# A change to a kernel

A Trainium2 kernel in raw Bass. Each change is traced through the code before it is run; then its result is given, and at the end why.

## The inputs

From the reference program:

~~~python
kernel_name = 'mk_flamingo_gated_d1_seqx_r8_08b214'
~~~

The reference program's inputs, by name, type and shape:

~~~text
x: float32 [1, 1024, 128]
ctx_1024: float32 [1, 6404, 128]
mask_Bx1xS2_ik0: int32 [1, 1, 6404]
g_xattn: float32 [1]
g_ffn: float32 [1]
L0_xattn_Wq: float32 [128, 128]
L0_xattn_bq: float32 [128]
L0_xattn_Wk: float32 [128, 128]
L0_xattn_bk: float32 [128]
L0_xattn_Wv: float32 [128, 128]
L0_xattn_bv: float32 [128]
L0_xattn_Wo: float32 [128, 128]
L0_xattn_bo: float32 [128]
L0_ffn_attn_norm_w: float32 [128]
L0_ffn_ffn_norm_w: float32 [128]
L0_ffn_qkv_w: float32 [128, 1536]
L0_ffn_qkv_b: float32 [1536]
L0_ffn_proj_w: float32 [1024, 128]
L0_ffn_proj_b: float32 [128]
L0_ffn_attn_sink: float32 [16]
L0_ffn_gate_w: float32 [128, 32]
L0_ffn_gate_b: float32 [32]
L0_ffn_W_up: float32 [32, 128, 256]
L0_ffn_W_down: float32 [32, 128, 128]
~~~

## The kernel

This version passes the check below. Parts that the changes do not touch are left out, as marked.

~~~python
from contextlib import ExitStack
import numpy as np
import concourse.bass as bass
from concourse import mybir
F32 = mybir.dt.float32
F32R = mybir.dt.float32r
BF16 = mybir.dt.bfloat16
I32 = mybir.dt.int32
U32 = mybir.dt.uint32
ALU = mybir.AluOpType
ACT = mybir.ActivationFunctionType
X = mybir.AxisListType.X
P = 128
S = 1024
D = 128
NT = S // P
SK = 6404
KC = 126
# ... lines 19 to 32 left out
NB = S // QB
QT = QB // P
NG = H // 4
HF = 16
KV = 4
DH = 64
# ... lines 39 to 63 left out
class Chain:
    def __init__(self, engine, sem):
        self.engine, self.sem, self.count = engine, sem, 0
    def __call__(self, instruction):
        self.count += 1
        instruction.then_inc(self.sem, 1)
        self.engine.wait_ge(self.sem, self.count)
def build(nc, a, out):
    with ExitStack() as root:
        sb_of, sem_of = {}, {}
        def sb(name, shape, dt=F32, ctx=root):
            return ctx.enter_context(nc.sbuf_tensor(name, shape, dt))
        def sem(name):
            return root.enter_context(nc.semaphore(name))
        ps = root.enter_context(nc.psum_tensor("ps", [P, 8, 512], F32))
        const = sb("const", [P, C_END])
        ident = const[:, C_ID:C_ID + P]
        x0 = sb("x0", [P, NT, D])
        x1 = sb("x1", [P, NT, D])
        stats = sb("stats", [P, NT, 6])
        mv = sb("mv", [P, NT, 2])
        st = sb("st", [P, 8, NT])
        gates = sb("gates", [P, 2])
        tanhs = sb("tanhs", [P, 2])
        k_dram = nc.dram_tensor("k_scratch", [NCE + 1, P, NP, KC], BF16).ap()
        v_dram = nc.dram_tensor("v_scratch", [NCE + 1, KC, H * (DK + 1)], F32).ap()
# ... lines 90 to 96 stand in the diff
        cs = sb("cs", [P, S])
        sinks = sb("sinks", [P, HF])
        wp = sb("wp", [P, HF * DH // P, D])
        bp = sb("bp", [P, D])
        norm2 = sb("norm2", [P, D])
        wg = sb("wg", [P, NE])
        bg = sb("bg", [P, NE])
        w_raw = sb("w_raw", [P, EB, 2 * FF + D])
        zeros = sb("zeros", [P, 512], BF16)
        in5, cs_in, sink_in, in7 = (sem(n) for n in ("in5", "cs_in", "sink_in", "in7"))
        expert_in = [sem(f"expert_in{n}") for n in range(EB)]
# ... lines 108 to 112 left out
        def moments(own, src, tiles):
            for t in tiles:
                last = nc.vector.bn_stats(stats[:, t, :], src[:, t, :])
            own(last)
            for t in tiles:
                last = nc.vector.bn_aggr(mv[:, t, :], stats[:, t, :])
            own(last)
        def layer_norm(own, root_is_ready, var_is_ready, src, dst):
            moments(own, src, range(NT))
            nc.vector.tensor_scalar(st[:, 2, :], mv[:, :, 1], EPS, None, ALU.add).then_inc(var_is_ready, 1)
            nc.vector.wait_ge(*root_is_ready)
            own(nc.vector.reciprocal(st[:, 4, :], st[:, 3, :]))
            for t in range(NT):
                last = nc.vector.tensor_scalar(dst[:, t, :], src[:, t, :], mv[:, t, 0:1], st[:, 4, t:t + 1],
                                               ALU.subtract, ALU.mult)
            own(last)
        def rms_scale(own, root_is_ready, src, dst, weight, done):
            nc.vector.wait_ge(*root_is_ready)
            own(nc.vector.reciprocal(st[:, 5, :], st[:, 3, :]))
            for t in range(NT):
                last = nc.vector.scalar_tensor_tensor(dst[:, t, :], src[:, t, :], st[:, 5, t:t + 1], weight[:, :],
                                                      ALU.mult, ALU.mult)
                if t % 4 == 3:
                    last.then_inc(done, 1)
        with ExitStack() as cross:
            q_all = sb("q_all", [P, 2, NP, S], BF16, cross)
# ... lines 139 to 151 left out
            qp = sb("qp", [P, 3, S], BF16, cross)
            qext = sb("qext", [EXT, S], BF16, cross)
            w_in, bk_in_ready, bk_ready, q_zero, q_written, q_loaded = (
                sem(n) for n in ("wkv_in", "bk_in_ready", "bk_ready", "q_zero", "q_written", "q_loaded"))
            chunk_in = [sem(f"chunk_in{n}") for n in range(2)]
            valid_in = [sem(f"valid_in{n}") for n in range(2)]
# ... lines 158 to 165 left out
            with ExitStack() as ph:
                xn = sb("xn", [P, NT, D], F32, ph)
                xT = sb("xT", [P, S], F32, ph)
                qf = sb("qf", [P, S], F32, ph)
                qr = sb("qr", [P, S], F32, ph)
# ... lines 171 to 176 left out
                consts_in, x_in, wq_in, mask_in, late_in = (sem(n) for n in
                                                             ("consts_in", "x_in", "wq_in", "mask_in", "late_in"))
                dve_own1, var_ready1, root_ready1, xn_ready, flag_ready, pos_ready = (
                    sem(n) for n in ("dve_own1", "var_ready1", "root_ready1", "xn_ready", "flag_ready", "pos_ready"))
                xt_in_psum, xt_ready, q_in_psum, q_parts_ready, tanh_ready, list_ready, q_ready = (
                    sem(n) for n in ("xt_in_psum", "xt_ready", "q_in_psum", "q_parts_ready", "tanh_ready",
                                     "list_ready", "q_ready"))
                q_high, q_mid, bk_step, ext_ready = (sem(n) for n in ("q_high", "q_mid", "bk_step", "ext_ready"))
# ... lines 185 to 188 left out
                def _(pool):
                    nc.gpsimd.memset(qext[:, :], 0.0)
                    nc.gpsimd.memset(bk[:, :, :].rearrange("p n r -> p (n r)").bitcast(F32), 0.0)
                    nc.gpsimd.memset(rows_m[:, :, :], 0.0).then_inc(ext_ready, 1)
                    pool.wait_ge(ext_ready, 1)
                    nc.gpsimd.memset(qext[0:3, :], 1.0).then_inc(ext_ready, 1)
                    for n, col in enumerate((C_BA, C_BB)):
                        pool.wait_ge(bk_step, 3 * n + 1)
                        nc.gpsimd.tensor_scalar(bk_sub[:, :, :], bk_high[:, :, :], const[0:5, col:col + 1], None,
                                                ALU.mult).then_inc(bk_step, 1)
                        pool.wait_ge(bk_step, 3 * n + 2)
                        nc.gpsimd.tensor_tensor((bk_in, bk)[n][0:5, :, :], bk_in[:, :, :], bk_sub[:, :, :], ALU.add
                                                ).then_inc((bk_step, bk_ready)[n], 1)
                    nc.gpsimd.memset(q_all[:, :, :, :].rearrange("p h n s -> p (h n s)").bitcast(F32), 0.0
                                     ).then_inc(q_zero, 1)
                @block.sync
                def _(sp):
# ... lines 206 to 223 left out
                    for half in range(2):
# ... lines 225 to 229 left out
                        sp.dma_start(q_dram[r:r + EXT, :, :],
                                     qext[:, :].unsqueeze(1).broadcast_to([EXT, NP, S])).then_inc(q_written, 16)
                @block.vector
                def _(dve):
# ... lines 234 to 248 left out
                    own(nc.vector.tensor_scalar(onehot[:, :], const[0:NC, C_IOTA:C_IOTA + NC],
                                                fl[:, 3:4], fl[:, 2:3], ALU.is_equal, ALU.mult))
# ... lines 251 to 255 left out
                    own(nc.vector.tensor_scalar(chunk_list[0:1, NCE + 1:NCE + 2], ps[0:1, 3, 0:1], -1.0, None,
                                                ALU.add))
# ... lines 258 to 262 left out
                    for n in range(2):
                        dve.wait_ge(q_in_psum, n + 1)
                        own(nc.vector.tensor_scalar(qf[:, 512 * n:512 * n + 512], ps[:, 6 + n, :], bq[:, 0:1],
                                                    float(DK) ** -0.5, ALU.add, ALU.mult))
                        nc.vector.engine_nop().then_inc(q_ready, 1)
                    for n in range(2):
                        r = slice(512 * n, 512 * n + 512)
                        dve.wait_ge(q_high, n + 1)
                        nc.vector.tensor_tensor(qr[:, r], qf[:, r], qp[:, 0, r], ALU.subtract).then_inc(q_ready, 1)
                    for n in range(2):
                        r = slice(512 * n, 512 * n + 512)
                        dve.wait_ge(q_mid, n + 1)
                        nc.vector.tensor_tensor(qp[:, 2, r], qr[:, r], qp[:, 1, r], ALU.subtract
                                                ).then_inc(q_parts_ready, 1)
                @block.scalar
                def _(act):
                    act.wait_ge(var_ready1, 1)
                    nc.scalar.activation(st[:, 3, :], st[:, 2, :], ACT.Sqrt).then_inc(root_ready1, 1)
                    act.wait_ge(bk_in_ready, 16)
                    act.wait_ge(consts_in, 16)
                    nc.scalar.copy(bk_high[:, :, :], bk_in[:, :, :]).then_inc(bk_step, 1)
                    act.wait_ge(bk_step, 3)
                    nc.scalar.copy(bk_high[:, :, :], bk_in[:, :, :]).then_inc(bk_step, 1)
                    for n in range(2):
                        act.wait_ge(q_ready, n + 1)
                        nc.scalar.copy(qp[:, 0, 512 * n:512 * n + 512], qf[:, 512 * n:512 * n + 512]
                                       ).then_inc(q_high, 1)
                    for n in range(2):
                        act.wait_ge(q_ready, n + 3)
                        nc.scalar.copy(qp[:, 1, 512 * n:512 * n + 512], qr[:, 512 * n:512 * n + 512]
                                       ).then_inc(q_mid, 1)
                    act.wait_ge(late_in, 64)
                    nc.scalar.activation(tanhs[:, :], gates[:, :], ACT.Tanh).then_inc(tanh_ready, 1)
                    act.wait_ge(tanh_ready, 1)
                @block.tensor
                def _(pe):
# ... lines 299 to 319 left out
            with ExitStack() as ph:
# ... lines 321 to 327 left out
                pool_passed = sem("pool_passed")
                sp_passed2, act_passed = sem("sp_passed2"), sem("act_passed")
                unmasked_ready, dve_own2 = sem("unmasked_ready"), sem("dve_own2")
                kv_written = [sem(f"kv_written{n}") for n in range(2)]
                masked, k_in_psum, v_in_psum, high_ready, rest_ready, mid_ready, k_ready, v_ready = (
                    sem(n) for n in ("masked", "k_in_psum", "v_in_psum", "high_ready", "rest_ready", "mid_ready",
# ... lines 334 to 340 left out
                def _(sp):
# ... lines 342 to 357 left out
                    for half in range(2):
                        r = slice(ROWS * half, ROWS * half + ROWS)
# ... lines 360 to 368 left out
                def _(pe):
                    n = pe.value_load(chunk_list[0:1, NCE:NCE + 1], min_val=1, max_val=NC)
                    pe.wait_ge(w_in, 48)
                    pe.wait_ge(bk_ready, 1)
                    def body(c, s):
                        pe.wait_ge(chunk_in[s], (c - s) * 16 + 32)
                        pe.wait_ge(v_ready, c + 1)
                        nc.tensor.matmul(ps[0:KC, 4 + s, 0:D], ctx_in[:, s, :], wv[:, :],
                                         start=True, stop=True).then_inc(v_in_psum, 1)
                        pe.wait_ge(masked, c + 1)
                        pe.wait_ge(rest_ready, c * 2 + 2)
                        for p in range(NP):
                            bank = ps[:, 2 * s + p // 4, KC * (p % 4):KC * (p % 4) + KC]
                            nc.tensor.matmul(bank, wk[:, p, :], ctx_m[:, s, :], start=True, stop=False)
                            last = nc.tensor.matmul(bank, bk[:, p, :], rows_m[:, s, :], start=False, stop=True)
                        last.then_inc(k_in_psum, 1)
                    each_chunk(pe, n, body)
                @block.scalar
                def _(act):
                    n = act.value_load(chunk_list[0:1, NCE:NCE + 1], min_val=1, max_val=NC)
                    def body(c, s):
                        act.wait_ge(k_in_psum, c + 1)
                        act.sem_inc(act_passed, 1)
                        act.wait_ge(rest_ready, c * 2 + 2)
                        nc.scalar.copy(flat(k_high, s), kbanks(s)).then_inc(high_ready, 1)
                        load_chunk(act, c + 2, s)
                        act.wait_ge(k_ready, c + 1)
                        for b in range(2):
                            act.wait_ge(rest_ready, c * 2 + (b + 5))
                            nc.scalar.copy(flat(k_mid, s)[:, b, :], flat(k_rest, s)[:, b, :]).then_inc(mid_ready, 1)
                    each_chunk(act, n, body)
                @block.gpsimd
                def _(pool):
                    n = pool.value_load(chunk_list[0:1, NCE:NCE + 1], min_val=1, max_val=NC)
                    pool.wait_ge(w_in, 48)
                    def body(c, s):
                        pool.wait_ge(chunk_in[s], (c - s) * 16 + 32)
                        pool.sem_inc(pool_passed, 1)
                        pool.wait_ge(rest_ready, c * 2 + 2)
                        pool.sem_inc(pool_passed, 1)
                        nc.gpsimd.tensor_scalar(unmasked[:, s, :], mask_b[:, s, :], 0.0, 0.0, ALU.is_equal,
                                                ALU.is_equal).then_inc(unmasked_ready, 1)
                        pool.wait_ge(unmasked_ready, c + 1)
                        nc.gpsimd.tensor_tensor(ctx_m[:, s, :], ctx_in[:, s, :], unmasked[:, s, :], ALU.mult)
                        nc.gpsimd.tensor_scalar(rows_m[0:5, s, :], unmasked[0:5, s, :], const[0:5, C_ROW4:C_ROW4 + 1],
                                                None, ALU.max).then_inc(masked, 1)
                    each_chunk(pool, n, body)
                @block.vector
                def _(dve):
# ... lines 418 to 422 left out
                    def body(c, s):
                        dve.wait_ge(high_ready, c + 1)
                        dve.wait_ge(k_ready, c + 2)
                        for b in range(2):
                            nc.vector.scalar_tensor_tensor(flat(k_rest, s)[:, b, :], flat(k_high, s)[:, b, :],
                                                           const[:, C_KA:C_KA + 1], kbanks(s)[:, b, :],
                                                           ALU.mult, ALU.add).then_inc(rest_ready, 1)
# ... lines 430 to 432 left out
                        nc.vector.scalar_tensor_tensor(vv[:, s, :, 0:DK],
# ... lines 434 to 436 left out
                                                       ALU.mult, ALU.add)
# ... lines 438 to 440 left out
                        for b in range(2):
                            dve.wait_ge(mid_ready, c * 2 + (b + 1))
                            last = nc.vector.scalar_tensor_tensor(flat(k_out, s)[:, b, :], flat(k_mid, s)[:, b, :],
                                                                  const[:, C_KB:C_KB + 1], flat(k_rest, s)[:, b, :],
                                                                  ALU.mult, ALU.add)
                        last.then_inc(k_ready, 1)
                    each_chunk(dve, n, body)
            with ExitStack() as ph:
# ... lines 449 to 460 left out
                dve_own3, zeros_ready, ends_in, sp_passed = (sem(n) for n in ("dve_own3", "zeros_ready", "ends_in",
                                                                             "sp_passed"))
                max_t, max_rows_ready, max_rows_in = sem("max_t"), sem("max_rows_ready"), sem("max_rows_in")
                oacc_saved = sem("oacc_saved")
# ... lines 465 to 477 left out
                def _(sp):
                    n = sp.value_load(chunk_list[0:1, NCE:NCE + 1], min_val=1, max_val=NC)
                    m = sp.value_load(chunk_list[0:1, NCE + 1:NCE + 2], min_val=0, max_val=NC - 1)
                    def load_k(dst, c, z):
                        sp.dma_start(dst, k_dram[bass.ds(c, 1)].rearrange("c r p k -> (c r) p k")).then_inc(z, 16)
                    def load_v(dst, c, z):
                        sp.dma_start(dst, v_dram[bass.ds(c, 1)].rearrange("c k n -> (c k) n")).then_inc(z, 16)
# ... lines 485 to 501 left out
                        if one:
                            sp.wait_ge(max_rows_ready, stage + 1)
                            for j in range(3):
                                for half in range(2):
                                    r = ROWS * half + ROW_MAX + j
                                    sp.dma_start(q_all[r:r + 1, half, :, QB * stage:QB * stage + QB],
                                                 neg_p[NP * half:NP * half + NP, j, :]).then_inc(max_rows_in, 16)
                    for s in range(EB):
                        load_expert(sp, s, s)
                    sp.wait_ge(max_rows_in, NB * 96)
                @block.gpsimd
# ... lines 513 to 519 stand in the diff
                    for dst, src in ((wp[:, :, :], a["proj_w"].rearrange("(f p) d -> p f d", p=P)),
                                     (bp[:, :], a["proj_b"].partition_broadcast(P)),
                                     (norm2[:, :], a["ffn_norm_w"].partition_broadcast(P)),
                                     (wg[:, :], a["gate_w"]), (bg[:, :], a["gate_b"].partition_broadcast(P))):
                        pool.dma_start(dst, src).then_inc(in7, 16)
                @block.tensor
                def _(pe):
                    n = pe.value_load(chunk_list[0:1, NCE:NCE + 1], min_val=1, max_val=NC)
                    m = pe.value_load(chunk_list[0:1, NCE + 1:NCE + 2], min_val=0, max_val=NC - 1)
                    pe.wait_ge(zeros_ready, 1)
                    pe.wait_ge(ends_in, 48)
# ... lines 531 to 611 left out
                def _(act):
# ... lines 613 to 616 left out
                    for stage in range(1, NB + 1):
# ... lines 618 to 634 left out
                        nc.scalar.copy(oacc[:, stage - 1, :, :].rearrange("p (b g) q -> p b (g q)", b=2),
                                       ps[:, AC:AC + 2, :]).then_inc(oacc_saved, 1)
                @block.vector
                def _(dve):
# ... lines 639 to 647 left out
                    for stage in range(NB):
# ... lines 649 to 667 left out
                        own(nc.vector.tensor_scalar(neg_f[:, :], ps[0:H, S1, 0:QB], -1.0, None, ALU.mult))
# ... lines 669 to 671 left out
                        own(nc.vector.tensor_tensor(neg_r[:, :], neg_f[:, :], neg_p[:, 0, :], ALU.subtract))
                        own(nc.vector.tensor_copy(neg_p[:, 1, :], neg_r[:, :]))
                        nc.vector.tensor_tensor(neg_p[:, 2, :], neg_r[:, :], neg_p[:, 1, :], ALU.subtract
# ... lines 675 to 677 left out
            with ExitStack() as ph:
                attn = sb("attn", [P, NT, D], F32, ph)
                attn_t = sb("attn_t", [P, S], F32, ph)
                recip = sb("recip", [P, 2, H], F32, ph)
                biased = sb("biased", [P, NT, D], F32, ph)
                heads_t, heads_free, attn_ready, at_in_psum, at_ready, y_in_psum, rec_ready = (
                    sem(n) for n in ("heads_t", "heads_free", "attn_ready", "at_in_psum", "at_ready",
                                     "y_in_psum", "rec_ready"))
                dve_own4 = sem("dve_own4")
                block = ph.enter_context(nc.Block())
                @block.tensor
                def _(pe):
# ... lines 690 to 710 left out
                def _(dve):
                    own = Chain(dve, dve_own4)
                    for t in range(NT):
# ... lines 714 to 717 left out
                        nc.vector.tensor_tensor(attn[:, t, :].rearrange("p (h d) -> p h d", d=DK), v[:, :, 0:DK],
                                                recip[:, t % 2, :].unsqueeze(2).broadcast_to([P, H, DK]),
                                                ALU.mult).then_inc(heads_free, 1)
# ... lines 721 to 723 left out
                    for n in range(2):
                        r = slice(4 * n, 4 * n + 4)
                        dve.wait_ge(y_in_psum, n + 1)
                        own(nc.vector.tensor_tensor(biased[:, r, :], ps[:, 4 + n, :].rearrange("p (t d) -> p t d", d=D),
                                                    bo[:, :].unsqueeze(1).broadcast_to([P, 4, D]), ALU.add))
                        own(nc.vector.scalar_tensor_tensor(
                            x1[:, r, :].rearrange("p t d -> p (t d)"), biased[:, r, :].rearrange("p t d -> p (t d)"),
                            tanhs[:, 0:1], x0[:, r, :].rearrange("p t d -> p (t d)"), ALU.mult, ALU.add))
        x2 = sb("x2", [P, NT, D])
        hT = sb("hT", [P, S])
        x3 = sb("x3", [P, NT, D])
        comb = sb("comb", [P, NT, NE])
        with ExitStack() as win:
            y_sb = sb("y_sb", [P, NT, HF * DH], F32, win)
            with ExitStack() as att:
                q_rot = sb("q_rot", [P, HF, S], F32, att)
                k_rot = sb("k_rot", [P, KV, S], F32, att)
# ... lines 741 to 759 stand in the diff
                                act.wait_ge(ks_psum, 2 * kv + n + 1)
                                nc.scalar.copy(k_rot[:, kv, 512 * n:512 * n + 512], ps[:, n, :]).then_inc(ks_free, 1)
                    @block.vector
# ... lines 763 to 775 stand in the diff
                                                    ps[:, 2 + m % 2, :].rearrange("p (t d) -> p t d", t=2),
                                                    bvv[:, :].unsqueeze(1).broadcast_to([P, 2, KV * DH]), ALU.add
# ... lines 778 to 787 stand in the diff
                    @block.tensor
                    def _(pe):
                        for t in range(NT):
                            pe.wait_ge(h_ready, t // 4 + 1)
# ... lines 792 to 798 stand in the diff
                                pe.wait_ge(v_free, m - 1)
                            for t in (2 * m, 2 * m + 1):
                                last = nc.tensor.matmul(ps[:, 2 + m % 2, 256 * (t % 2):256 * (t % 2) + 256],
                                                        hT[:, P * t:P * t + P], wvv[:, :], start=True, stop=True)
                            last.then_inc(v_psum, 1)
                        for m in range(HF + KV):
                            f = HF + m if m < KV else m - KV
                            for n in range(2):
# ... lines 807 to 822 stand in the diff
                    identb = sb("identb", [P, P], BF16, ph)
                    neg_sinks = sb("neg_sinks", [P, HF], F32, ph)
                    neg4 = sb("neg4", [P, 4], F32, ph)
                    neg_m = sb("neg_m", [P, NT, HF], F32, ph)
                    sums = sb("sums", [P, NT, HF], F32, ph)
                    sink_w = sb("sink_w", [P, 2, HF], F32, ph)
                    pw = sb("pw", [P, 2, 4, 2 * P], F32, ph)
                    pt = sb("pt", [P, 2, 4, 2, P], F32, ph)
                    band_ready, dve_own6, s_ready, m_ready, p_ready, t_ready, pt_ready, y_ready, y_free = (
                        sem(n) for n in ("band_ready", "dve_own6", "s_ready", "m_ready", "p_ready",
                                         "t_ready", "pt_ready", "y_ready", "y_free"))
                    red, sink_arg, sink_exp = sem("red"), sem("sink_arg"), sem("sink_exp")
                    block = ph.enter_context(nc.Block())
                    UNITS = NT * KV
                    @block.tensor
                    def _(pe):
                        pe.wait_ge(band_ready, 1)
                        for m in range(UNITS + 2):
                            if m < UNITS:
                                t, g = divmod(m, KV)
                                if m >= 2:
                                    pe.wait_ge(p_ready, m - 1)
                                for b in range(2):
                                    bank = ps[:, 2 * (m % 2) + b, :]
                                    nc.tensor.matmul(bank, identb[:, :],
                                                     band[:, min(t, 1), :, :, :].rearrange("p h k c -> p (h k c)"),
                                                     start=True, stop=False)
                                    for j in range(2):
                                        head = 4 * g + 2 * b + j
                                        c0 = 256 * j + (0 if t else P)
                                        last = nc.tensor.matmul(ps[:, 2 * (m % 2) + b, c0:256 * j + 256],
                                                                q_rot[:, head, P * t:P * t + P],
# ... lines 855 to 868 left out
                            if m >= 2:
                                k = m - 2
                                t, g = divmod(k, KV)
# ... lines 872 to 881 left out
                                if g == KV - 1:
                                    last.then_inc(y_ready, 1)
                    @block.scalar
                    def _(act):
                        for m in range(UNITS):
                            t, g = divmod(m, KV)
                            act.wait_ge(m_ready, m + 1)
                            if m >= 2:
                                act.wait_ge(t_ready, m - 1)
                            for j in range(4):
                                last = nc.scalar.activation(pw[:, m % 2, j, :],
                                                            ps[:, 2 * (m % 2) + j // 2, 256 * (j % 2):256 * (j % 2) + 256],
                                                            ACT.Exp, bias=neg_m[:, t, 4 * g + j:4 * g + j + 1],
                                                            accum_out=sums[:, t, 4 * g + j:4 * g + j + 1])
                            last.then_inc(p_ready, 1)
                            if g == KV - 1:
                                act.wait_ge(sink_arg, t + 1)
                                nc.scalar.activation(sink_w[:, t % 2, :], sink_w[:, t % 2, :], ACT.Exp
                                                     ).then_inc(sink_exp, 1)
                    @block.vector
                    def _(dve):
# ... lines 903 to 912 left out
                        own(nc.vector.tensor_scalar(neg_sinks[:, :], sinks[:, :], -1.0, None, ALU.mult))
                        for m in range(UNITS + 2):
                            if m < UNITS:
                                t, g = divmod(m, KV)
# ... lines 917 to 923 left out
                                if g == KV - 1:
                                    nc.vector.tensor_tensor(sink_w[:, t % 2, :], sinks[:, :], neg_m[:, t, :], ALU.add
# ... lines 926 to 931 left out
                            if m >= 2 and (m - 2) % KV == KV - 1:
                                t = (m - 2) // KV
                                dve.wait_ge(y_ready, t + 1)
                                dve.wait_ge(sink_exp, t + 1)
                                own(nc.vector.tensor_tensor(sums[:, t, :], sums[:, t, :], sink_w[:, t % 2, :], ALU.add))
                                own(nc.vector.reciprocal(sums[:, t, :], sums[:, t, :]))
                                nc.vector.tensor_tensor(y_sb[:, t, :].rearrange("p (h d) -> p h d", d=DH),
                                                        ps[:, 6:8, :].rearrange("p b (h d) -> p (b h) d", d=DH),
                                                        sums[:, t, :].unsqueeze(2).broadcast_to([P, HF, DH]), ALU.mult
                                                        ).then_inc(y_free, 1)
            h_high = sb("h_high", [P, S], F32R, win)
            h_low = sb("h_low", [P, S], F32R, win)
            w_high = sb("w_high", [P, EB, 2 * FF + D], F32R, win)
            w_low = sb("w_low", [P, EB, 2 * FF + D], F32R, win)
            c_rows = sb("c_rows", [P, EB, S], F32, win)
            c_t = sb("c_t", [NE, S], F32, win)
            w_high_ready, w_low_ready, c_written = (sem(n) for n in ("w_high_ready", "w_low_ready", "c_written"))
            c_in = [sem(f"c_in{n}") for n in range(EB)]
# ... lines 950 to 952 left out
            g_ready, u_ready, gated = (sem(n) for n in ("g_ready", "u_ready", "gated"))
            G0, U0, A0 = 0, 2, 4
            def three(bank, w, a_h, a_l, s, start, signal):
                nc.tensor.matmul(bank, w_high[:, s, w], a_h, start=start, stop=False, skip_group_check=True)
                nc.tensor.matmul(bank, w_low[:, s, w], a_h, start=False, stop=False, skip_group_check=True)
                nc.tensor.matmul(bank, w_high[:, s, w], a_l, start=False, stop=True, skip_group_check=True
                                 ).then_inc(signal, 1)
            def up(k):
                s, n = k // 2 % EB, k % 2
                r = slice(512 * n, 512 * n + 512)
                three(ps[:, G0 + n, :], slice(FF, 2 * FF), h_high[:, r], h_low[:, r], s, True, g_ready)
                three(ps[:, U0 + n, :], slice(0, FF), h_high[:, r], h_low[:, r], s, True, u_ready)
            with ExitStack() as ph:
# ... lines 966 to 974 left out
                dve_own7, var7, root7, h2_ready, yt_psum, yt_ready, pr_psum, h2t_psum, h2t_ready, gl_psum = (
                    sem(n) for n in ("dve_own7", "var7", "root7", "h2_ready", "yt_psum", "yt_ready", "pr_psum",
                                     "h2t_psum", "h2t_ready", "gl_psum"))
                ew_arg, ew_exp = sem("ew_arg"), sem("ew_exp")
                h_high_ready, h_low_ready, comb_ready, ct_psum, ct_ready = (
                    sem(n) for n in ("h_high_ready", "h_low_ready", "comb_ready", "ct_psum", "ct_ready"))
                block = ph.enter_context(nc.Block())
                @block.sync
                def _(sp):
                    sp.wait_ge(ct_ready, 2)
                    sp.dma_start(c_dram, c_t[:, :]).then_inc(c_written, 16)
                @block.gpsimd
                def _(pool):
                    for s in range(2):
                        pool.wait_ge(w_high_ready, s + 1)
                        nc.gpsimd.tensor_tensor(w_low[:, s, :], w_raw[:, s, :], w_high[:, s, :].bitcast(F32),
                                                ALU.subtract).then_inc(w_low_ready, 1)
                    for n in range(2):
                        pool.wait_ge(h_high_ready, n + 1)
                        nc.gpsimd.tensor_tensor(h_low[:, 512 * n:512 * n + 512], hT[:, 512 * n:512 * n + 512],
                                                h_high[:, 512 * n:512 * n + 512].bitcast(F32), ALU.subtract
                                                ).then_inc(h_low_ready, 1)
                    pool.wait_ge(h_low_ready, 2)
                    pool.wait_ge(w_low_ready, 2)
                @block.tensor
                def _(pe):
                    pe.wait_ge(in7, 80)
                    for t in range(NT + 1):
                        if t < NT:
                            for f in range(8):
                                b = 2 * (t % 2) + f // 4
                                last = nc.tensor.transpose(ps[:, b, P * (f % 4):P * (f % 4) + P],
                                                           y_sb[:, t, P * f:P * f + P], ident)
# ... lines 1008 to 1021 left out
                    for t in range(NT):
                        pe.wait_ge(h2t_ready, t // 4 + 1)
                        last = nc.tensor.matmul(ps[:, 6, NE * t:NE * t + NE], hT[:, P * t:P * t + P], wg[:, :],
# ... lines 1025 to 1037 left out
                def _(act):
                    for s in range(2):
                        act.wait_ge(expert_in[s], 32)
                        nc.scalar.copy(w_high[:, s, :], w_raw[:, s, :]).then_inc(w_high_ready, 1)
                    for t in range(NT):
                        for b in range(2):
                            act.wait_ge(yt_psum, 2 * t + b + 1)
                            if t >= 2:
                                act.wait_ge(pr_psum, t - 1)
                            nc.scalar.copy(y_t[:, t % 2, 4 * b:4 * b + 4, :].rearrange("p f c -> p (f c)"),
                                           ps[:, 2 * (t % 2) + b, :]).then_inc(yt_ready, 1)
                    act.wait_ge(var7, 1)
                    nc.scalar.activation(st[:, 3, :], st[:, 2, :], ACT.Sqrt).then_inc(root7, 1)
                    for n in range(2):
                        act.wait_ge(h2t_psum, n + 1)
                        nc.scalar.copy(hT[:, 512 * n:512 * n + 512], ps[:, n, :]).then_inc(h2t_ready, 1)
                        nc.scalar.copy(h_high[:, 512 * n:512 * n + 512], ps[:, n, :]).then_inc(h_high_ready, 1)
                    act.wait_ge(ew_arg, 1)
                    nc.scalar.activation(ew[:, :, :], ew[:, :, :], ACT.Exp).then_inc(ew_exp, 1)
                @block.vector
                def _(dve):
                    own = Chain(dve, dve_own7)
                    dve.wait_ge(in7, 80)
                    for n in range(2):
                        r = slice(4 * n, 4 * n + 4)
                        own(nc.vector.tensor_tensor(x3[:, r, :], x2[:, r, :],
                                                    bp[:, :].unsqueeze(1).broadcast_to([P, 4, D]), ALU.add))
                        dve.wait_ge(pr_psum, 4 * n + 4)
                        own(nc.vector.tensor_tensor(x3[:, r, :], ps[:, 4 + n, :].rearrange("p (t d) -> p t d", d=D),
                                                    x3[:, r, :], ALU.add))
# ... lines 1068 to 1070 left out
                    nc.vector.tensor_scalar(st[:, 2, :], st[:, 6, :], EPS, None, ALU.add).then_inc(var7, 1)
# ... lines 1072 to 1082 left out
                    nc.vector.tensor_tensor(ew[:, :, :], top[:, :, 0:TOPK], top[:, :, 0:1].broadcast_to([P, NT, TOPK]),
                                            ALU.subtract).then_inc(ew_arg, 1)
# ... lines 1085 to 1090 left out
                    for j in range(TOPK):
                        dst = comb if j == 0 else eq
# ... lines 1093 to 1102 left out
            with ExitStack() as ph:
# ... lines 1104 to 1109 left out
                scaled_ready, d_done, low_ready8 = (sem(n) for n in ("scaled_ready", "d_done", "low_ready8"))
                silu_ready, high_ready8 = sem("silu_ready"), sem("high_ready8")
                acc_ready, acc_back, dve_own8, o_ready, o_out, sp_passed8, pool_passed8 = (
                    sem(n) for n in ("acc_ready", "acc_back", "dve_own8", "o_ready", "o_out", "sp_passed8",
# ... lines 1114 to 1123 left out
                def _(sp):
                    sp.wait_ge(c_written, 16)
                    for s in range(EB):
                        load_c(sp, s, s)
                    def body(e, last):
                        if not last:
                            for s in range(EB):
                                sp.wait_ge(w_low_ready, e + (s + 1))
                                sp.sem_inc(sp_passed8, 1)
                                load_expert(sp, e + EB + s, s)
                                sp.wait_ge(scaled_ready, 2 * e + (2 * s + 4))
                                sp.sem_inc(sp_passed8, 1)
                                load_c(sp, e + EB + s, s)
                    turns(sp, body)
                    sp.wait_ge(o_ready, 1)
                    sp.dma_start(out.rearrange("b (t p) d -> p (b t) d", p=P), x1[:, :, :]).then_inc(o_out, 16)
                    sp.wait_ge(o_out, 16)
                @block.tensor
                def _(pe):
# ... lines 1143 to 1165 left out
                def _(act):
                    def gate(e, k):
                        act.wait_ge(g_ready, 2 * e + (k + 1))
                        act.wait_ge(scaled_ready, 2 * e + (k + 1))
                        nc.scalar.activation(silu[:, k % 2, :], ps[:, G0 + k % 2, :], ACT.Silu).then_inc(silu_ready, 1)
                    gate(0, 0)
                    def body(e, last):
                        for k in range(UE):
                            if not (last and k == UE - 1):
                                gate(e, k + 1)
                            act.wait_ge(gated, 2 * e + (k + 3))
                            act.wait_ge(d_done, 2 * e + (k + 1))
                            nc.scalar.copy(a_high[:, k % 2, :], act_f[:, k % 2, :]).then_inc(high_ready8, 1)
                            if k % 2 == 0 and k // 2 < slots(last):
                                s = (k // 2 + 2) % EB
                                act.wait_ge(expert_in[s], 32 // EB * (e + (k // 2 + 2 - s)) + 32)
                                nc.scalar.copy(w_high[:, s, :], w_raw[:, s, :]).then_inc(w_high_ready, 1)
                    turns(act, body)
                    act.wait_ge(d_done, 2 * NE + 2)
                    nc.scalar.copy(acc_t[:, 0:512], ps[:, A0, :]).then_inc(acc_ready, 1)
                @block.gpsimd
                def _(pool):
                    def body(e, last):
                        for k in range(UE):
                            s, n = k // 2, k % 2
                            if n == 0:
                                pool.wait_ge(c_in[s], 16 // EB * e + 16)
                                pool.sem_inc(pool_passed8, 1)
                            pool.wait_ge(silu_ready, 2 * e + (k + 1))
                            pool.wait_ge(gated, 2 * e + (k + 1))
                            nc.gpsimd.tensor_tensor(scaled[:, n, :], silu[:, n, :], c_rows[:, s, 512 * n:512 * n + 512],
                                                    ALU.mult).then_inc(scaled_ready, 1)
                    turns(pool, body)
                @block.vector
                def _(dve):
# ... lines 1201 to 1209 left out
                    def body(e, last):
                        for k in range(UE):
# ... lines 1212 to 1216 left out
                            if k % 2 == 0 and k // 2 < slots(last):
                                s = (k // 2 + 2) % EB
                                dve.wait_ge(w_high_ready, e + (k // 2 + 3))
                                nc.vector.tensor_tensor(w_low[:, s, :], w_raw[:, s, :], w_high[:, s, :].bitcast(F32),
                                                        ALU.subtract).then_inc(w_low_ready, 1)
# ... lines 1222 to 1236 left out
    for _ in range(3):
# ... lines 1238 to 1320 left out
~~~

## The check

Each version is built for the chip and then run in the instruction-level simulator with its race detector on. The run must end, and the outputs must be finite and agree with the reference within bounds. A version can fail by a data race, a semaphore race, a deadlock, NaN or inf, wrong values, a read of memory that it has not written, or a refusal by the build. The simulator fills memory that was never written with NaN and refuses most reads of bytes that still belong to an earlier tile. The race detector takes semaphore waits and drains, with what follows from them, as order. Queue order serves between TensorE's matmuls and transposes, except in the row-tile case below; on another engine it does not order a compute instruction's write after an earlier compute instruction's read, whatever the distance. It also counts as data races, when nothing orders them, two engines on one PSUM bank and 32-partition quadrant, reads included; two matmuls from different row tiles of one tiling mode into one bank and quadrant; and two Pool instructions in which different Q7 cores both read or both write the same 16 partitions, the cores being counted from each operand's start partition. A wait on an engine's compute instruction covers its earlier compute instructions. Most reads of SBUF or PSUM bytes last written under another tensor's name are refused, padding included.

## Change 1, to the kernel above

~~~diff
--- before.py
+++ after.py
@@ -90,7 +90,6 @@
         c_dram = nc.dram_tensor("expert_weight_scratch", [NE, S], F32).ap()
         q_dram = nc.dram_tensor("q_scratch", [P, NP, S], BF16).ap()
         norm_w = sb("norm_w", [P, D])
-        wqk = sb("wqk", [P, HF + KV, P])
         bqk = sb("bqk", [P, HF + KV])
         wvv = sb("wvv", [P, KV * DH])
         bvv = sb("bvv", [P, KV * DH])
@@ -513,7 +512,7 @@
                 def _(pool):
                     pool.wait_ge(ends_in, 48)
                     pool.dma_start(norm_w[:, :], a["attn_norm_w"].partition_broadcast(P)).then_inc(in5, 16)
-                    for dst, src in ((wqk[:, :, :], a["wqk"]), (bqk[:, :], a["bqk"]), (wvv[:, :], a["wvv"]),
+                    for dst, src in ((bqk[:, :], a["bqk"]), (wvv[:, :], a["wvv"]),
                                      (bvv[:, :], a["bvv"].partition_broadcast(P)), (cs[:, :], a["cs"])):
                         pool.dma_start(dst, src).then_inc(cs_in, 16)
                     pool.dma_start(sinks[:, :], a["sink"].partition_broadcast(P)).then_inc(sink_in, 16)
@@ -741,19 +740,44 @@
                 v_tok = sb("v_tok", [P, NT, KV * DH], F32, att)
                 with ExitStack() as ph:
                     h = sb("h", [P, NT, D], F32, ph)
-                    k_cs = sb("k_cs", [P, KV, S], F32, ph)
+                    k_cs = sb("k_cs", [P, 2, S], F32, ph)
+                    wqk = y_sb[:, :, :].rearrange("p t n -> p (t n)")[:, 0:(HF + KV) * P].rearrange(
+                        "p (f n) -> p f n", n=P)
+                    wqk_low = sb("wqk_low", [P, HF + KV, P], F32R, ph)
+                    wqk_high = sb("wqk_high", [P, HF + KV, P], F32R, ph)
+                    ht_high = sb("ht_high", [P, S], F32R, ph)
+                    ht_low = sb("ht_low", [P, S], F32R, ph)
+                    WB = 5
+                    wqk_in, wqk_high_ready, wqk_ready, ht_high_ready, ht_low_ready = (
+                        sem(n) for n in ("wqk_in", "wqk_high_ready", "wqk_ready", "ht_high_ready", "ht_low_ready"))
                     dve_own5, var5, root5, h_ready, ht_psum, ht_ready = (
                         sem(n) for n in ("dve_own5", "var5", "root5", "h_ready", "ht_psum", "ht_ready"))
                     v_psum, v_free, qk_psum, qk_free, ks_psum, ks_free = (
                         sem(n) for n in ("v_psum", "v_free", "qk_psum", "qk_free", "ks_psum", "ks_free"))
                     block = ph.enter_context(nc.Block())
+                    @block.sync
+                    def _(sp):
+                        sp.dma_start(wqk, a["wqk"]).then_inc(wqk_in, 16)
+                    @block.gpsimd
+                    def _(pool):
+                        for b in range((HF + KV) // WB):
+                            f = slice(WB * b, WB * b + WB)
+                            pool.wait_ge(wqk_high_ready, b + 1)
+                            nc.gpsimd.tensor_tensor(wqk_low[:, f, :], wqk[:, f, :], wqk_high[:, f, :].bitcast(F32),
+                                                    ALU.subtract).then_inc(wqk_ready, 1)
+                        pool.wait_ge(wqk_ready, (HF + KV) // WB)
                     @block.scalar
                     def _(act):
+                        act.wait_ge(wqk_in, 16)
+                        for b in range((HF + KV) // WB):
+                            f = slice(WB * b, WB * b + WB)
+                            nc.scalar.copy(wqk_high[:, f, :], wqk[:, f, :]).then_inc(wqk_high_ready, 1)
                         for n in range(2):
                             act.wait_ge(var5, n + 1)
                             nc.scalar.activation(st[:, 3, :], st[:, 2, :], ACT.Sqrt).then_inc(root5, 1)
                         for n in range(2):
                             act.wait_ge(ht_psum, n + 1)
+                            nc.scalar.copy(ht_high[:, 512 * n:512 * n + 512], ps[:, n, :]).then_inc(ht_high_ready, 1)
                             nc.scalar.copy(hT[:, 512 * n:512 * n + 512], ps[:, n, :]).then_inc(ht_ready, 1)
                         for kv in range(KV):
                             for n in range(2):
@@ -763,13 +787,17 @@
                     def _(dve):
                         own = Chain(dve, dve_own5)
                         layer_norm(own, (root5, 1), var5, x1, x2)
-                        moments(own, x2, range(NT))
-                        own(nc.vector.tensor_tensor(st[:, 6, :], mv[:, :, 0], mv[:, :, 0], ALU.mult))
-                        own(nc.vector.tensor_tensor(st[:, 6, :], st[:, 6, :], mv[:, :, 1], ALU.add))
+                        own(nc.vector.tensor_tensor(st[:, 6, :], st[:, 4, :], st[:, 4, :], ALU.mult))
+                        own(nc.vector.tensor_tensor(st[:, 6, :], st[:, 6, :], mv[:, :, 1], ALU.mult))
                         nc.vector.tensor_scalar(st[:, 2, :], st[:, 6, :], EPS, None, ALU.add).then_inc(var5, 1)
                         dve.wait_ge(in5, 16)
                         rms_scale(own, (root5, 2), x2, h, norm_w, h_ready)
-                        dve.wait_ge(cs_in, 80)
+                        for n in range(2):
+                            r = slice(512 * n, 512 * n + 512)
+                            dve.wait_ge(ht_high_ready, n + 1)
+                            nc.vector.tensor_tensor(ht_low[:, r], ps[:, n, :], ht_high[:, r].bitcast(F32),
+                                                    ALU.subtract).then_inc(ht_low_ready, 1)
+                        dve.wait_ge(cs_in, 64)
                         for m in range(NT // 2):
                             dve.wait_ge(v_psum, m + 1)
                             nc.vector.tensor_tensor(v_tok[:, 2 * m:2 * m + 2, :],
@@ -778,10 +806,12 @@
                                                     ).then_inc(v_free, 1)
                         for m in range(HF + KV):
                             f = HF + m if m < KV else m - KV
-                            dst = k_cs[:, m, :] if m < KV else q_rot[:, f, :]
+                            dst = k_cs[:, m % 2, :] if m < KV else q_rot[:, f, :]
                             for n in range(2):
                                 u = 2 * m + n
                                 dve.wait_ge(qk_psum, u + 1)
+                                if 2 <= m < KV:
+                                    dve.wait_ge(ks_psum, 2 * (m - 2) + n + 1)
                                 nc.vector.scalar_tensor_tensor(dst[:, 512 * n:512 * n + 512], ps[:, 4 + u % 4, :],
                                                                bqk[:, f:f + 1], cs[:, 512 * n:512 * n + 512],
                                                                ALU.add, ALU.mult).then_inc(qk_free, 1)
@@ -792,7 +822,7 @@
                             last = nc.tensor.transpose(ps[:, t // 4, P * (t % 4):P * (t % 4) + P], h[:, t, :], ident)
                             if t % 4 == 3:
                                 last.then_inc(ht_psum, 1)
-                        pe.wait_ge(cs_in, 80)
+                        pe.wait_ge(cs_in, 64)
                         pe.wait_ge(ht_ready, 2)
                         for m in range(NT // 2):
                             if m >= 2:
@@ -807,16 +837,23 @@
                                 u = 2 * m + n
                                 if u >= 4:
                                     pe.wait_ge(qk_free, u - 3)
-                                nc.tensor.matmul(ps[:, 4 + u % 4, :], wqk[:, f, :], hT[:, 512 * n:512 * n + 512],
-                                                 start=True, stop=True).then_inc(qk_psum, 1)
-                            if 2 <= m < 2 + KV:
+                                r = slice(512 * n, 512 * n + 512)
+                                pe.wait_ge(ht_low_ready, 2)
+                                pe.wait_ge(wqk_ready, f // WB + 1)
+                                bank = ps[:, 4 + u % 4, :]
+                                nc.tensor.matmul(bank, wqk_high[:, f, :], ht_high[:, r], start=True, stop=False)
+                                nc.tensor.matmul(bank, wqk_low[:, f, :], ht_high[:, r], start=False, stop=False)
+                                nc.tensor.matmul(bank, wqk_high[:, f, :], ht_low[:, r], start=False, stop=True
+                                                 ).then_inc(qk_psum, 1)
+                            if 1 <= m < 1 + KV:
                                 for n in range(2):
-                                    u = 2 * (m - 2) + n
+                                    u = 2 * (m - 1) + n
                                     pe.wait_ge(qk_free, u + 1)
                                     if u >= 2:
                                         pe.wait_ge(ks_free, u - 1)
                                     nc.tensor.matmul(ps[:, n, :], const[:, C_SUM:C_SUM + P],
-                                                     k_cs[:, m - 2, 512 * n:512 * n + 512], start=True, stop=True
+                                                     k_cs[:, (m - 1) % 2, 512 * n:512 * n + 512],
+                                                     start=True, stop=True
                                                      ).then_inc(ks_psum, 1)
                 with ExitStack() as ph:
                     band = sb("band", [P, 2, 2, 2, P], BF16, ph)
~~~

### Trace

1. The hunks in order.
- The root tile `wqk` and its Pool load go; `cs_in` now gets four DMAs.
- `k_cs` shrinks to 2 slots. `wqk` becomes a view of `y_sb`. New F32R tiles: `wqk_low`, `wqk_high`, `ht_high`, `ht_low`. Five new semaphores.
- New SP load into `wqk`; new Pool block writing `wqk_low`; ScalarE copies into `wqk_high`.
- ScalarE copies `ps[:, n, :]` into `ht_high` ahead of the copy into `hT`.
- VectorE drops the second `moments`, forms `st[:, 6, :]` from `st[:, 4, :]`, writes `ht_low` from banks 0 and 1, waits `cs_in` 64.
- VectorE writes `k_cs[:, m % 2, :]` under a new `ks_psum` wait.
- TensorE waits `cs_in` 64, runs three matmuls per unit into banks 4 to 7, and moves the `C_SUM` matmul to m = 1..4.

2. `cs_in`: `bqk`, `wvv`, `bvv`, `cs` give 4 × 16 = 64. Both waits ask for the full 64, so all four have landed.

3. The `wqk` view. It spans 20 × 128 = 2560 of the 8 × 1024 = 8192 columns of `y_sb`. The DMA writes them under the name `y_sb`. ScalarE reads after `act.wait_ge(wqk_in, 16)`. Pool batch b waits `wqk_high_ready` b + 1, b = 0..3, and so follows both the DMA and the copy. Does the next phase overwrite `y_sb` early? Its write follows `dve.wait_ge(y_ready, t + 1)`, hence TensorE work that comes after `pe.wait_ge(wqk_ready, 4)`, met at f = 16 (16 // 5 + 1 = 4). That count covers every Pool read, and through it every ScalarE read. Lines 732 to 740 put `y_sb` in a fresh scope after the cross phase; the SP load has no wait of its own and rests on the block boundary.

4. Space. Removed: `wqk` 10 KiB, half of `k_cs` 8 KiB. Added: 10 + 10 + 4 + 4 = 28 KiB. Net growth is 10 KiB per partition; `C_END`, `EB`, `FF` and `NE` are left out, so the total cannot be formed.

5. Pool neighbours. The four subtractions touch disjoint f slices, and all operands start at partition 0, so each Q7 core keeps its own 16 partitions. All operands lie in SBUF, which Pool may use.

6. The shortened statistics. `st[:, 4, :]` holds 1/sqrt(var + EPS), written under `own`. `mv[:, :, 1]` still holds the variance of `x1`. The product var/(var + EPS) is the mean square of `x2`, whose mean is zero up to rounding. Each step is chained by `own`. The second write of `st[:, 2, :]` follows `root5` 1, so the first Sqrt has read it. `rms_scale` writes `st[:, 5, :]`, not slot 4. The values agree in arithmetic.

7. Banks 0 and 1 after the transposes. ScalarE, for each n, runs:
`act.wait_ge(ht_psum, n + 1)`,
`nc.scalar.copy(ht_high[...], ps[:, n, :]).then_inc(ht_high_ready, 1)`,
`nc.scalar.copy(hT[...], ps[:, n, :]).then_inc(ht_ready, 1)`.
VectorE runs `dve.wait_ge(ht_high_ready, n + 1)` and then `tensor_tensor(ht_low[:, r], ps[:, n, :], ht_high[:, r].bitcast(F32), ...)`. The operands are legal: one PSUM input, one SBUF input.

8. Is the VectorE read of bank n ordered against the second ScalarE read of bank n? Take n = 0. `ht_high_ready` reaches 1 when the first copy ends. That releases VectorE onto bank 0, partitions 0 to 127. The next ScalarE instruction is the `hT` copy, bank 0, partitions 0 to 127. It has no wait before it. A wait on a ScalarE instruction covers earlier ones, and the `hT` copy is later. Looking for another edge: the VectorE waits before this point are `root5` 1 and 2, `in5` and its own chain; the Sqrt that raises `root5` to 2 stands before both copies. VectorE never waits on `ht_ready`. In the other direction, ScalarE does not wait on `ht_low_ready`; its next wait is `ht_psum` 2, raised by TensorE transposes that depend on `h_ready`, which VectorE raises before the `ht_low` write.

9. The same for n = 1. `ht_high_ready` 2 covers the `ht_high` copy of bank 1 and the `hT` copy of bank 0, but the `hT` copy of bank 1 comes after it. The Trainium skill, page "PSUM — Partial Sum Buffer", states that two engines on one bank and quadrant collide even when both only read, ScalarE with VectorE included. The check counts the same pair as a data race. So on both banks a ScalarE read and a VectorE read share all four quadrants with nothing between them. Both sides are printed in full in the diff, and the missing edge is missing on every schedule.

10. Could anything stop the run before step 8? `ht_psum` is raised at t = 3 and t = 7 after `h_ready` 1 and 2, which `rms_scale` raises after `root5` 2. ScalarE reaches the Sqrts after four copies that need only `wqk_in`. No cycle blocks the path to the copies.

11. The matmul groups. u = 0: m = 0, f = 16, bank 4, waits `ht_low_ready` 2 and `wqk_ready` 4. `ht_low_ready` 2 follows `ht_high_ready` 2, so `ht_high` is covered. u = 4 reuses bank 4 after `qk_free` 1; u = 39 uses bank 7 after `qk_free` 36, the read of u = 35. Each group opens with `start=True` on a whole bank. The dropped term low × low is second order.

12. The `C_SUM` matmuls overwrite banks 0 and 1. At m = 1, n = 0, TensorE has passed `ht_ready` 2 and `ht_low_ready` 2, so all earlier reads of those banks are done. u = 2 waits `ks_free` 1; u = 7 waits `ks_free` 6, the copy of u = 5 out of bank 1.

13. `k_cs` slots. VectorE m = 2, n = 0 rewrites slot 0 after `ks_psum` 1, the matmul at TensorE m = 1 that read slot 0, half 0. m = 3, n = 1 waits `ks_psum` 4, the read of slot 1, half 1 at TensorE m = 2. TensorE m = 4 reads slot 1 after `qk_free` 7 and 8, the writes of VectorE m = 3. Cycle test: TensorE m = 2 sums need `qk_free` 3 and 4 only; m = 3 needs `qk_free` 5, from VectorE u = 4, which needs `qk_psum` 5 and `ks_psum` 1, both already issued. The loop advances.

14. Weighing. The counts, the view of `y_sb`, the two-slot `k_cs` and the statistics close. A refusal for 10 KiB more SBUF, or over the F32R operands, would come first but is only possible; the printed lines do not show it, and the Trainium skill does not say more on those operands. The unordered ScalarE and VectorE reads of bank 0, then bank 1, follow from printed lines on every schedule. The forecast is a data race, met at the `hT` copy of `ps[:, 0, :]` against the `ht_low` subtraction.

Verdict before the run: it fails with a data race (chance of passing: 5 in 100).

### Result

The version failed with a data race.

~~~text
PsumBankConflict: PSUM bank conflict (core 0): DVE READ(ps) and the earlier Activation READ(ps) both use PSUM bank 0, partitions 0-31, and nothing orders them: the earlier instruction is Activation instruction #390 and engine DVE is only synchronized with Activation instructions through #389.
Prior Instruction I-6624 : ACT TensorCopy out=[dt.float32@hT_set:[[1024, 128], [1, 512]]] in=[dt.float32@ps_set:[[4096, 128], [1, 512]]]  update:S[ht_ready]++1
Current Instruction I-6695 : DVE TensorTensor wait:S[ht_high_ready]>=1 out=[dt.float32r@ht_low_set:[[1024, 128], [1, 512]]] in=[dt.float32@ps_set:[[4096, 128], [1, 512]], dt.float32@ht_high_set:[[1024, 128], [1, 512]]] op=AluOpType.subtract  update:S[ht_low_ready]++1
~~~

## Trying a fix

Steps 8 and 9 found this: I-6624, ScalarE's `hT` copy (#390), raises `ht_ready`; I-6695, the `ht_low` subtraction, waits only for `ht_high_ready` 1, hence #389. Both read bank 0. VectorE must wait for `ht_ready` n + 1, which covers bank 1 too.

~~~diff
--- before.py
+++ after.py
@@ -796,4 +796,5 @@
                             r = slice(512 * n, 512 * n + 512)
                             dve.wait_ge(ht_high_ready, n + 1)
+                            dve.wait_ge(ht_ready, n + 1)
                             nc.vector.tensor_tensor(ht_low[:, r], ps[:, n, :], ht_high[:, r].bitcast(F32),
                                                     ALU.subtract).then_inc(ht_low_ready, 1)
~~~

`ht_ready` n + 1 is raised by the last ScalarE read of bank n before the sums, so both reads are ordered. Those copies wait on nothing VectorE does after `rms_scale`, so no cycle forms, and TensorE overwrites the banks only after `ht_low_ready` 2. No space is added. The build evidently succeeded; what remains is a hidden fault in the F32R groups, the two-slot `k_cs` or left-out lines. Chance of passing: 88 in 100.

The patched version passed the check.

The run confirms that the added `dve.wait_ge(ht_ready, n + 1)` removes the conflict; the patched version was not run on a chip. The patch cures the fault, and all of the change stays. The `ht_high_ready` wait is now implied. A ScalarE wait for `ht_low_ready` before that copy would be another place to mend; no run tested it.

## Why change 1 failed

The rule that decides the case comes from the message and from the Trainium skill, page "PSUM — Partial Sum Buffer": two engines on one bank and quadrant collide even when both only read. Before the change, the `hT` copy was the only printed reader of the transposes, so no such pair arose.

By that page a chip would be harmed where the two reads overlap: a collision error and wrong data for the readers. This version on a chip: not run.

The trace in hindsight. The forecast was right. Step 8 decided it, and steps 8 and 9 hold. The twin conflict on bank 1 from step 9 was not reported, as the message names only bank 0; the added wait, with n = 1, orders that pair as well. The build accepted the version, which settles the doubts of steps 4 and 14 on space and F32R operands. Step 3 rested on the block boundary for the unguarded load into `y_sb`; the patched version keeps that load and passes. Step 4 lacked left-out constants. Step 13 is wrong in one word: the sums at TensorE m = 2 need not `qk_free` 3 and 4 only, since they also wait for `ks_free` 1 and 2. ScalarE raises those after `ks_psum` 1 and 2, from the sums at m = 1, so the conclusion that no cycle forms still stands.

To carry over. When a change adds a second engine as reader of a PSUM bank, check that each of its accesses is ordered against every access of the other engine to the same bank and quadrant, reads included. A wait for the instruction that produces its SBUF operand does not cover a later read by the same engine.
